# A change to a kernel

A Trainium2 kernel in raw Bass. Each change is traced through the code before it is run; then its result is given, and at the end why.

## The inputs

From the reference program:

~~~python
kernel_name = 'mk_adaln_d1_jaxref_r4_592ea4'
~~~

The reference program's inputs, by name, type and shape:

~~~text
L0_attn_x: float32 [8, 1024, 256]
L0_attn_w_down_q: float32 [128, 256]
L0_attn_w_down_kv: float32 [128, 256]
L0_attn_w_up_q: float32 [1024, 128]
L0_attn_w_up_k: float32 [1024, 128]
L0_attn_w_up_v: float32 [1024, 128]
L0_attn_w_out: float32 [256, 1024]
L0_attn_ln_scale: float32 [256]
L0_attn_ln_bias: float32 [256]
L0_ffn_W1: float32 [1024, 256]
L0_ffn_b1: float32 [1024]
L0_ffn_W2: float32 [256, 1024]
L0_ffn_b2: float32 [256]
L0_ffn_scale: float32 []
L0_c: float32 [8, 256]
L0_wmod: float32 [256, 1536]
~~~

## The kernel

This version passes the check below. Parts that the changes do not touch are left out, as marked.

~~~python
from contextlib import ExitStack
import concourse.bass as bass
from concourse import mybir
B, S, D = 8, 1024, 256
H, DH = 16, 64
R = 128
HID = 1024
P = 128
NP = H // 2
NT = S // P
KD = D // P
NH = HID // P
HALF = 512
NHALF = S // HALF
TPH = HALF // P
LORA = 4
EPS = 1e-5
SCALE = DH ** -0.5
M_RING = 3
M_PROJ, M_SUM, M_MAX, M_ROW = 8, 2, 4 * NT, 2
M_PREP = M_PROJ + M_MAX + M_ROW
M_STEP = M_PREP + M_SUM
M_BEFORE = M_PREP
M_LAST = M_PREP + (NP - 2) * M_STEP
M_FIN = M_LAST + M_SUM
M_OUT = M_FIN + M_SUM
M_PROJ0 = M_OUT + NT // 2
M_LORA = M_PROJ0 + M_PROJ
M_TAIL = M_LORA + 4
QUARTERS = NT // 2
M_ALL = M_TAIL + M_MAX + M_ROW + QUARTERS
T_RING = 3
T_TR, T_C, T_V = 4, 4, 2 * NT
T_A = T_TR + T_C + T_V
T_PAIR = 4 * NT
T_NEXT = NP * T_PAIR
T_TR2 = T_NEXT + T_A
T_FFN = T_TR2 + T_TR
T_ALL = T_FFN + QUARTERS * NH // 2
TAIL = [("ffn1", 0), ("max", 0, 6), ("ffn1", 1), ("max", 6, 12), ("ffn2", 0), ("max", 12, 18),
# ... lines 41 to 48 left out
P_RING = 8
ADDS = 4 * (NT - 1)
PV = 2 * NT
def b_given(n):
    return not (isinstance(n, int) and n == 0)
def build(nc, x, w_pair, w_v, w_down, w_out, w1, w2, ln_cols, b1_cols, b2, lora_scale,
          c_cols, w_mod, rope, ident_in, diag_in, out):
    f32, f32r = mybir.dt.float32, mybir.dt.float32r
    ALU, ACT, AX = mybir.AluOpType, mybir.ActivationFunctionType, mybir.AxisListType
    mod_d = nc.dram_tensor("mod_rows", [B, 6 * D], f32, kind="Internal").ap()
    base_d = nc.dram_tensor("first_base", [P, NT, D], f32, kind="Internal").ap()
    inv_d = nc.dram_tensor("inverse_sums", [2, S], f32, kind="Internal").ap()
    ctx = ExitStack()
    with ctx:
        def sb(name, shape, dt=f32, stack=ctx):
            return stack.enter_context(nc.sbuf_tensor(name, shape, dt))
        def sem(name):
            return ctx.enter_context(nc.semaphore(name))
        ident = sb("ident", [P, P])
        ones = sb("ones", [P, P])
        diag = sb("diag", [NT, NT])
# ... lines 70 to 76 left out
        cos_sin = sb("cos_sin", [P, 2, S])
# ... lines 78 to 83 left out
        VS = sb("VS", [P, NP, S])
        wp = [sb(f"wp{u}", [P, 4, P]) for u in range(2)]
        sums = sb("sums", [P, S])
# ... lines 87 to 90 left out
        mv = sb("mv", [P, NT, 2])
        ve = sb("ve", [P, NT])
        rstd = sb("rstd", [P, NT])
        mxp = sb("mxp", [P, 2 * NT, 2])
        mx = sb("mx", [P, 2 * NT])
        sodd = sb("sodd", [P, KD, 2 * LORA])
        T2m = [[sb(f"T2m{u}{h}", [P, S], f32r) for h in range(2)] for u in range(2)]
        T2s = [[sb(f"T2s{u}{h}", [P, S], f32r) for h in range(2)] for u in range(2)]
        def shared(*layouts):
            made = []
            for n, layout in enumerate(layouts):
                stack = ctx if n == len(layouts) - 1 else ExitStack()
                made += [sb(name, shape, dt, stack) for name, shape, dt in layout]
                if n < len(layouts) - 1:
                    stack.close()
            return made
# ... lines 107 to 122 left out
        nbuf, rot = shared([("nbuf", [P, NT, D], f32)], [("rot", [P, 2, S], f32)])
        obuf, tmp = shared([("obuf", [P, 2, 2, D], f32)], [("tmp", [P, 2, HALF], f32)])
# ... lines 125 to 128 left out
        MB = [ctx.enter_context(nc.psum_tensor(f"M{i}", [P, HALF], f32)) for i in range(M_RING)]
        TB = [ctx.enter_context(nc.psum_tensor(f"T{i}", [P, HALF], f32)) for i in range(T_RING)]
        OB = [ctx.enter_context(nc.psum_tensor(f"O{i}", [P, HALF], f32)) for i in range(2)]
# ... lines 132 to 138 left out
        m_used = sem("m_used")
        t_ready = sem("t_ready")
        t_used = sem("t_used")
        rope_done = sem("rope_done")
        hi_done = sem("hi_done")
        lo_done = sem("lo_done")
        max_done = sem("max_done")
# ... lines 146 to 166 left out
        stored = [sem(f"stored{i}") for i in range(2)]
        LOADS = 11
        block = ctx.enter_context(nc.Block())
        def steps(eng, b, step):
            step(8 * b, 0, 0, True, False)
            with eng.Fori(0, (NP - 2) // 2) as i:
                for r in (1, 2):
                    step(8 * b + (2 * i + r), 2 * i + r, r % 2, True, True)
            step(8 * b + NP - 1, NP - 1, (NP - 1) % 2, False, True)
        def m_at(b, offset):
            return M_BEFORE + b * M_ALL + offset
        def m_base(b, p):
            if isinstance(p, int) and p == 0:
                return m_at(b, 0)
            return m_at(b, M_PREP + (p - 1) * M_STEP)
        def t_at(b, offset):
            return T_A + b * T_ALL + offset
        @block.sync
        def _(sp):
            for dst, src in ((ident[:, :], ident_in), (diag[:, :], diag_in), (ln_t[:, :], ln_cols),
# ... lines 187 to 189 left out
                             (cos_sin[:, :, :], rope), (wo[:, :, :], w_out), (wd[:, :, :, :], w_down)):
                sp.dma_start(dst, src).then_inc(const_in, 16)
            sp.wait_ge(rows_done, 3)
            for i in range(2):
                half = slice(i * B // 2, (i + 1) * B // 2)
                sp.dma_start(mod_d[half, :], modr[half, :]).then_inc(stored[i], 16)
            for i in range(2):
                sp.wait_ge(stored[i], 16)
            def finish(g, m_sums):
                sp.wait_ge(m_used, m_sums)
                for h in range(2):
                    sp.dma_start(cs[:, h, :], sums[64 * h:64 * h + 1, :]).then_inc(cs_in, 16)
                sp.wait_ge(inv_done, g)
                for h in range(2):
                    sp.dma_start(inv_d[h, :].rearrange("(p j) -> p j", p=P), rc[:, h, :]).then_inc(inv_out, 16)
                sp.wait_ge(inv_out, 32 * g)
                for h in range(2):
                    sp.dma_start(rb[64 * h:64 * h + 64, :], inv_d[h:h + 1, :].partition_broadcast(64))\
                        .then_inc(rb_in, 16)
            def load_a(b):
                sp.dma_start(xt[:, :, :], x[bass.ds(b, 1), :, :].rearrange("a (t p) d -> p (a t) d", p=P))\
                    .then_inc(x_in, 16)
                for m in range(3):
                    sp.dma_start(mod_a[:, m:m + 1, :],
                                 mod_d[bass.ds(b, 1), m * D:(m + 1) * D].partition_broadcast(P))\
                        .then_inc(x_in, 16)
                sp.dma_start(wv[:, :], w_v).then_inc(wv_in, 16)
                sp.dma_start(wp[0][:, :, :], w_pair[0]).then_inc(wp_in[0], 16)
            def load_b(b):
                sp.dma_start(xres[:, :, :], base_d).then_inc(base_in, 16)
                for j, m in enumerate((2, 5)):
                    sp.dma_start(mod_b[:, j:j + 1, :],
                                 mod_d[bass.ds(b, 1), m * D:(m + 1) * D].partition_broadcast(P))\
                        .then_inc(base_in, 16)
# ... lines 224 to 230 left out
            with sp.Fori(0, B) as b:
                after = (b + 1) % B
                def step(g, p, u, prep, fin):
                    if prep:
                        if fin:
                            sp.wait_ge(pv_done, PV * g - PV + 1)
                        sp.dma_start(wp[1 - u][:, :, :], w_pair[bass.ds(p + 1, 1), :, :, :]
                                     .rearrange("a p k n -> p (a k) n")).then_inc(wp_in[1 - u], 16)
                        if fin:
                            sp.wait_ge(pv_done, PV * g)
                        sp.dma_start(Vp[1 - u][:, :, :], VS[:, bass.ds(p + 1, 1), :]).then_inc(v_in[1 - u], 16)
                    else:
                        sp.wait_ge(pv_done, PV * g)
                        load_a(after)
                    if fin:
                        finish(g, m_base(b, p) + (M_PROJ if prep else 0) + M_SUM)
                steps(sp, b, step)
                sp.wait_ge(modulated, 4 * b + 8)
                sp.dma_start(base_d, xt[:, :, :]).then_inc(base_out, 16)
                sp.wait_ge(pv_done, PV * 8 * b + PV * NP)
                sp.wait_ge(add_done, ADDS * 8 * b + ADDS * NP)
                sp.dma_start(w1_sb[:, :, :], w1).then_inc(wc_in, 16)
                sp.dma_start(w2_sb[:, :, :], w2).then_inc(wc_in, 16)
                finish(8 * b + NP, m_at(b, M_OUT))
                for w in range(QUARTERS):
# ... lines 256 to 259 left out
                    sp.dma_start(out[bass.ds(b, 1), 2 * w * P:2 * (w + 1) * P, :]
                                 .rearrange("a (t p) d -> p (a t) d", p=P), obuf[:, w % 2, :, :])\
                        .then_inc(stored[w % 2], 16)
                sp.wait_ge(base_out, 16 * b + 32)
                load_b(after)
            for i in range(2):
                sp.wait_ge(stored[i], 16 + 32 * B)
            sp.wait_ge(base_in, 48 * (B + 1))
            sp.wait_ge(v_in[0], 16 * (4 * B + 1))
        @block.tensor
        def _(pe):
# ... lines 271 to 283 left out
            def m_bank(base, j):
                pe.wait_ge(m_used, base if j < M_RING else base + (j - M_RING + 1))
                return MB[j % M_RING]
            def t_bank(base, j):
                if j >= T_RING:
                    pe.wait_ge(t_used, base + (j - T_RING + 1))
                elif not (isinstance(base, int) and base == 0):
                    pe.wait_ge(t_used, base)
                return TB[j % T_RING]
            def transposes(base, j, src):
                k, half = j // NHALF, j % NHALF
                bank = t_bank(base, j)
                for c in range(TPH):
                    mm = pe.transpose(bank[:, c * P:(c + 1) * P],
                                      src[:, TPH * half + c, k * P:(k + 1) * P], ident[:, :])
                mm.then_inc(t_ready, 1)
            def low_rank(base):
                for j in range(T_TR):
                    transposes(base, j, nbuf)
                pe.wait_ge(t_used, base + T_TR)
                for j in range(T_C):
                    kind, half = j // 2, j % 2
                    bank = t_bank(base + T_TR, j)
                    for k in range(KD):
                        mm = pe.matmul(bank[:, :], wd[:, k, kind, :], hT[:, k, half * HALF:(half + 1) * HALF],
                                       start=(k == 0), stop=(k == KD - 1))
                    mm.then_inc(t_ready, 1)
            def v_of(base):
                pe.wait_ge(t_used, base)
                for j in range(T_V):
                    t, f = j // 2, j % 2
                    pe.matmul(t_bank(base, j)[:, :], cT[:, 1, t * P:(t + 1) * P], wv[:, f * HALF:(f + 1) * HALF],
                              start=True, stop=True).then_inc(t_ready, 1)
            def proj(base, j, g, u):
                if j == 0:
                    pe.wait_ge(wp_in[u], 8 * (g - u) + 16)
                kind, half, swap = j // 4, j // 2 % 2, j % 2
                pe.matmul(m_bank(base, j)[:, :], wp[u][:, 2 * kind + swap, :],
                          cT[:, kind, half * HALF:(half + 1) * HALF],
                          start=True, stop=True).then_inc(m_ready, 1)
            def scores_max(base, j, n, g, u):
                if n == 0:
                    pe.wait_ge(hi_done, 8 * g + 8)
                    pe.wait_ge(lo_done, 4 * g + 2)
                h, t, half = n // (2 * NT), n // 2 % NT, n % 2
                pe.matmul(m_bank(base, j)[:, :], T1m[u][h][:, t * P:(t + 1) * P],
                          T1s[u][h][:, half * HALF:(half + 1) * HALF],
                          start=True, stop=True).then_inc(m_ready, 1)
            def max_rows(base, j, h, g):
                pe.wait_ge(max_done, g + 1)
                pe.transpose(m_bank(base, j)[0:NT, 0:P], mx[:, h * NT:(h + 1) * NT], ident[:, :])\
                    .then_inc(m_ready, 1)
            def sum_rows(base, j, half, g, u):
                pe.wait_ge(add_done, ADDS * g + ADDS)
                bank = m_bank(base, j)
                for h in range(2):
                    mm = pe.matmul(bank[64 * h:64 * h + 64, :], ones[:, 0:64],
                                   acc[:, u, h, half * HALF:(half + 1) * HALF], start=True, stop=True)
                mm.then_inc(m_ready, 1)
            pe.wait_ge(modulated, 4)
            low_rank(0)
            pe.wait_ge(wv_in, 16)
            v_of(T_TR + T_C)
            for j in range(M_PROJ):
                proj(0, j, 0, 0)
            for n in range(M_MAX):
                scores_max(0, M_PROJ + n, n, 0, 0)
            for h in range(2):
                max_rows(0, M_PROJ + M_MAX + h, h, 0)
            with pe.Fori(0, B) as b:
                def step(g, p, u, prep, fin):
                    mb, tb = m_base(b, p), t_at(b, p * T_PAIR)
                    n0 = 0
                    work = []
                    if prep:
                        work += [(n // 2, proj, (mb, n, g + 1, 1 - u)) for n in range(M_PROJ)]
                        n0 += M_PROJ
                    if fin:
                        work += [(4 + n, sum_rows, (mb, n0 + n, n, g - 1, 1 - u)) for n in range(M_SUM)]
                        n0 += M_SUM
                    if prep:
                        work += [(6 + n // 4, scores_max, (mb, n0 + n, n, g + 1, 1 - u)) for n in range(M_MAX)]
                        work += [(15, max_rows, (mb, n0 + M_MAX + h, h, g + 1)) for h in range(2)]
                    def values(i):
                        half, k = i // NT, i % NT
                        pe.wait_ge(t_used, tb + 2 * i + 2)
                        if k == 0 and fin:
                            pe.wait_ge(o_used, 2 * g - 1 + half)
                        if i == 0:
                            pe.wait_ge(v_in[u], 8 * (g - u) + 16)
                        for h in range(2):
                            mm = pe.matmul(OB[half][64 * h:64 * h + 64, :], Vp[u][:, k, 64 * h:64 * h + 64],
                                           Pt[:, (2 * i + h) % P_RING, :], start=(k == 0), stop=(k == NT - 1))
                        mm.then_inc(pv_done, 1)
                    pe.wait_ge(lo_done, 4 * g + 4)
                    for i in range(2 * NT):
                        half, k = i // NT, i % NT
                        for h in range(2):
                            if i == 0:
                                pe.wait_ge(m_used, mb - 1 + h if fin else mb)
                            bank = t_bank(tb, 2 * i + h)
                            q = slice(half * HALF, (half + 1) * HALF)
                            kk = slice(k * P, (k + 1) * P)
                            pe.matmul(bank[:, :], T1s[u][h][:, kk], T1m[u][h][:, q], start=True, stop=False)
                            pe.matmul(bank[:, :], T2s[u][h][:, kk], T2m[u][h][:, q], start=False, stop=True)\
                                .then_inc(t_ready, 1)
                        if i:
                            values(i - 1)
                        for at, what, args in work:
                            if at == i:
                                what(*args)
                    values(2 * NT - 1)
                steps(pe, b, step)
                pe.wait_ge(modulated, 4 * b + 8)
                low_rank(t_at(b, T_NEXT))
                for n in range(M_SUM):
                    sum_rows(m_at(b, M_FIN), n, n, 8 * b + NP - 1, (NP - 1) % 2)
                pe.wait_ge(norm_done, 8 * b + NP)
                for w in range(NT // 2):
                    bank = m_bank(m_at(b, M_OUT), w)
# ... lines 404 to 408 left out
                pe.wait_ge(wv_in, 16 * b + 32)
                v_of(t_at(b, T_NEXT + T_TR + T_C))
                for j in range(M_PROJ):
                    proj(m_at(b, M_PROJ0), j, 8 * b + 8, 0)
                pe.wait_ge(normed, 3 * NT * b + 5 * NT)
                for j in range(T_TR):
                    transposes(t_at(b, T_TR2), j, n2buf)
                for j in range(4):
                    g, k = j // 2, j % 2
                    pe.wait_ge(spread_done, KD * b + k + 1)
                    pe.matmul(m_bank(m_at(b, M_LORA), j)[:, :], ones[:, :], D_sb[:, k, LORA * g:LORA * (g + 1), :],
                              start=True, stop=True).then_inc(m_ready, 1)
                mt, j = m_at(b, M_TAIL), 0
                for what, *n in TAIL:
                    if what == "ffn1":
                        q, = n
                        pe.wait_ge(m_used, m_at(b, M_LORA + 2))
                        for f in range(0, NH, 2):
                            bank = t_bank(t_at(b, T_FFN), q * NH // 2 + f // 2)
# ... lines 428 to 457 left out
            def empty(base, j):
                act.wait_ge(t_ready, base + j + 1)
                return TB[j % T_RING]
            def take_low_rank(base):
                for j in range(T_TR):
                    k, half = j // NHALF, j % NHALF
                    act.activation(hT[:, k, half * HALF:(half + 1) * HALF], empty(base, j)[:, :], ACT.Identity,
                                   bias=ln_t[:, KD + k:KD + k + 1], scale=ln_t[:, k:k + 1]).then_inc(t_used, 1)
                for j in range(T_C):
                    kind, half = j // 2, j % 2
                    act.activation(cT[:, kind, half * HALF:(half + 1) * HALF], empty(base + T_TR, j)[:, :],
                                   ACT.Copy).then_inc(t_used, 1)
            def take_v(base):
                for j in range(T_V):
                    t, f = j // 2, j % 2
                    act.activation(VS[:, f * NP // 2:(f + 1) * NP // 2, t * P:(t + 1) * P],
                                   empty(base, j)[:, :].rearrange("p (f n) -> p f n", n=P),
                                   ACT.Copy).then_inc(t_used, 1)
            def high(n, g, u):
                if n % 4 == 0:
                    act.wait_ge(rope_done, 4 * g + 2 + 2 * (n // 4))
                h = n % 2 if n < 4 else n // 2 % 2
                src = rot[64 * h:64 * h + 64, n // 4, :]
                if n < 4:
                    dst = T1m[u][h][0:64, :] if n < 2 else T2m[u][h][64:128, :]
                else:
                    dst = T1s[u][h][0:64, :] if n % 2 == 0 else T1s[u][h][64:128, :]
                act.activation(dst, src, ACT.Copy).then_inc(hi_done, 1)
# ... lines 486 to 491 left out
                def output(half, g, p):
                    act.wait_ge(pv_done, PV * g + NT * (half + 1))
                    act.activation(VS[:, bass.ds(p, 1), half * HALF:(half + 1) * HALF],
                                   OB[half][:, :].rearrange("p (a n) -> p a n", a=1), ACT.Copy).then_inc(o_used, 1)
                def step(g, p, u, prep, fin):
                    tb = t_at(b, p * T_PAIR)
                    for j in range(T_PAIR):
                        half, k, h = j // (2 * NT), j // 2 % NT, j % 2
                        bank = empty(tb, j)
                        if fin or j >= P_RING:
                            act.wait_ge(pv_done, PV * g + (j - P_RING) // 2 + 1)
                            i = (j - P_RING) // 2
                            ih, ik = i // NT, i % NT
                            act.wait_ge(add_done, ADDS * g + 2 * (NT - 1) * ih + 2 * max(ik - 1, 0) + h + 1)
                        act.activation(Pt[:, j % P_RING, :], bank[:, :], ACT.Exp, scale=SCALE).then_inc(t_used, 1)
                        if fin and j == 3:
                            output(1, g - 1, p - 1)
                        if j == 19:
                            output(0, g, p)
                        if prep and 6 <= j < 14:
                            high(j - 6, g + 1, 1 - u)
# ... lines 513 to 534 left out
        def _(pool):
            pool.memset(ones[:, :], 1.0).then_inc(const_set, 1)
            pool.memset(neg_half[:, :], -0.5).then_inc(const_set, 1)
            for u in range(2):
                for h in range(2):
                    pool.memset(T2m[u][h][0:64, :].bitcast(f32), 0.0).then_inc(const_set, 1)
                    pool.memset(T2s[u][h][0:64, :].bitcast(f32), 0.0).then_inc(const_set, 1)
            pool.wait_ge(const_set, 10)
            for u in range(2):
                for h in range(2):
                    pool.memset(T2s[u][h][0:NT, :].bitcast(f32), 1.0).then_inc(const_set, 1)
            def inverse_root(n):
                pool.wait_ge(var_done, n + 1)
                pool.tensor_tensor(rstd[:, :], ve[:, :], neg_half[:, :], ALU.pow).then_inc(rstd_done, 1)
            inverse_root(0)
            inverse_root(1)
            with pool.Fori(0, B) as b:
                def step(g, p, u, prep, fin):
                    tb = t_at(b, p * T_PAIR)
                    for i in range(2 * NT):
                        half, k = i // NT, i % NT
                        if not prep and i in (5, 10):
                            inverse_root(3 * b + 2 + i // 10)
                        for h in range(2):
                            if k == 0:
                                continue
                            n = 2 * (NT - 1) * half + 2 * (k - 1) + h
                            j = 2 * i + h
                            pool.wait_ge(t_used, tb + j + 1)
                            if k > 1:
                                pool.wait_ge(add_done, ADDS * g + n - 1)
                            sl = acc[:, u, h, half * HALF:(half + 1) * HALF]
                            pool.tensor_tensor(sl, Pt[:, (j - 2) % P_RING, :] if k == 1 else sl,
                                               Pt[:, j % P_RING, :], ALU.add).then_inc(add_done, 1)
                steps(pool, b, step)
                inverse_root(3 * b + 4)
        @block.vector
        def _(dve):
            dve.wait_ge(const_in, 16 * LOADS)
            dve.wait_ge(exp_c, 1)
            dve.tensor_scalar(e_c[:, :], e_c[:, :], 1.0, None, ALU.add).then_inc(setup, 1)
            dve.wait_ge(setup, 1)
            dve.reciprocal(silu_c[:, :], e_c[:, :]).then_inc(setup, 1)
            dve.wait_ge(setup, 2)
            dve.tensor_tensor(silu_c[:, :], silu_c[:, :], c_sb[:, :], ALU.mult).then_inc(silu_done, 1)
            dve.wait_ge(mod_mm, 1)
            for n in range(3):
# ... lines 582 to 600 left out
            def layer_norm(ln, src, dst):
                for t in range(NT):
                    dve.bn_stats(stats[:, t, :], src[:, t, :]).then_inc(stats_done, 1)
                dve.wait_ge(stats_done, NT * ln + NT)
                me, qe, mo, qo = (stats[:, :, i] for i in (1, 2, 4, 5))
                dve.tensor_tensor(mv[:, :, 0], me, mo, ALU.add).then_inc(merged, 1)
                dve.tensor_tensor(mv[:, :, 1], me, mo, ALU.subtract).then_inc(merged, 1)
                dve.tensor_tensor(ve[:, :], qe, qo, ALU.add).then_inc(merged, 1)
                dve.wait_ge(merged, 6 * ln + 3)
                dve.tensor_scalar(mv[:, :, 0], mv[:, :, 0], 0.5, None, ALU.mult).then_inc(merged, 1)
                dve.scalar_tensor_tensor(out=mv[:, :, 1], in0=mv[:, :, 1], scalar=0.25, in1=mv[:, :, 1],
                                         op0=ALU.mult, op1=ALU.mult).then_inc(merged, 1)
                dve.tensor_scalar(ve[:, :], ve[:, :], 1.0 / D, EPS, ALU.mult, ALU.add).then_inc(merged, 1)
                dve.wait_ge(merged, 6 * ln + 6)
                dve.tensor_tensor(ve[:, :], ve[:, :], mv[:, :, 1], ALU.add).then_inc(var_done, 1)
                dve.wait_ge(rstd_done, ln + 1)
                for t in range(NT):
                    dve.tensor_scalar(dst[:, t, :], src[:, t, :], mv[:, t, 0:1], rstd[:, t:t + 1],
                                      ALU.subtract, ALU.mult).then_inc(normed, 1)
            def row(rows, j, n=NT):
                return rows[:, j:j + 1, :].broadcast_to([P, n, D])
            def first_norm(n):
                dve.wait_ge(x_in, 64 * n + 64)
                layer_norm(3 * n - 1 if b_given(n) else 0, xt, hbuf)
                dve.wait_ge(normed, 24 * n if b_given(n) else 8)
                dve.tensor_tensor(hbuf[:, :, :], hbuf[:, :, :], row(mod_a, 1), ALU.mult).then_inc(modulated, 1)
                dve.wait_ge(modulated, 4 * n + 1)
                dve.tensor_tensor(hbuf[:, :, :], hbuf[:, :, :], row(mod_a, 0), ALU.add).then_inc(modulated, 1)
                dve.wait_ge(modulated, 4 * n + 2)
            def second_norm(n):
                layer_norm(3 * n if b_given(n) else 1, hbuf, nbuf)
                dve.wait_ge(normed, 24 * n + 8 if b_given(n) else 16)
                dve.tensor_tensor(hbuf[:, :, :], hbuf[:, :, :], row(mod_a, 2), ALU.mult).then_inc(modulated, 1)
                dve.wait_ge(modulated, 4 * n + 3)
                dve.tensor_tensor(xt[:, :, :], xt[:, :, :], hbuf[:, :, :], ALU.add).then_inc(modulated, 1)
            def filled(base, j):
                dve.wait_ge(m_ready, base + j + 1)
                return MB[j % M_RING]
            def rotate(base, g):
                for j in range(M_PROJ):
                    kind, half, swap = j // 4, j // 2 % 2, j % 2
                    sl = slice(half * HALF, (half + 1) * HALF)
                    dst = tmp[:, half, :] if swap else rot[:, kind, sl]
                    dve.tensor_tensor(dst, filled(base, j)[:, :], cos_sin[:, swap, sl], ALU.mult)\
                        .then_inc(m_used, 1)
                    if swap:
                        dve.wait_ge(m_used, base + j + 1)
                        dve.tensor_tensor(rot[:, kind, sl], rot[:, kind, sl], tmp[:, half, :], ALU.add)\
                            .then_inc(rope_done, 1)
            def low(n, g, u):
                h, kind = n % 2, n // 2
                dve.wait_ge(hi_done, 8 * g + (1, 4, 5, 8)[n])
                rows = slice(64 * h, 64 * h + 64)
                high = (T1m[u][0], T2m[u][1], T1s[u][0], T1s[u][1])[n][rows, :]
                dst = (T1m if kind == 0 else T2s)[u][h][64:128, :]
                dve.tensor_tensor(dst, rot[rows, kind, :], high.bitcast(f32), ALU.subtract)\
                    .then_inc(lo_done, 1)
            def maxima(base, j, n):
                dve.tensor_reduce(mxp[:, n // 2, n % 2:n % 2 + 1], filled(base, j)[:, :], AX.X, ALU.max)\
                    .then_inc(m_used, 1)
            def rows_of_maxima(base, j, g, u):
                dve.wait_ge(m_used, base + j)
                dve.tensor_reduce(mx[:, :], mxp[:, :, :], AX.X, ALU.max).then_inc(max_done, 1)
                for h in range(2):
                    bank = filled(base, j + h)
                    dve.tensor_tensor(T2m[u][h][0:NT, :].rearrange("t (a n) -> t a n", n=P),
                                      bank[0:NT, 0:P].rearrange("t (a n) -> t a n", a=1)
                                      .broadcast_to([NT, NT, P]),
                                      diag[:, :].rearrange("t (a n) -> t a n", n=1)
                                      .broadcast_to([NT, NT, P]), ALU.mult).then_inc(m_used, 1)
            def take_sums(base, j):
                for half in range(NHALF):
                    dve.tensor_copy(sums[:, half * HALF:(half + 1) * HALF], filled(base, j + half)[:, :])\
                        .then_inc(m_used, 1)
            def invert(g):
                dve.wait_ge(cs_in, 32 * g)
                dve.reciprocal(rc[:, :, :], cs[:, :, :]).then_inc(inv_done, 1)
            def normalise(g, p):
                dve.wait_ge(rb_in, 32 * g)
                dve.wait_ge(o_used, 2 * g)
                sl = VS[:, bass.ds(p, 1), :]
                dve.tensor_tensor(sl, sl, rb[:, :].rearrange("p (a n) -> p a n", a=1), ALU.mult)\
                    .then_inc(norm_done, 1)
            first_norm(0)
            second_norm(0)
            rotate(0, 0)
            for n in range(4):
                low(n, 0, 0)
            for n in range(M_MAX):
                maxima(0, M_PROJ + n, n)
            rows_of_maxima(0, M_PROJ + M_MAX, 0, 0)
            with dve.Fori(0, B) as b:
                def step(g, p, u, prep, fin):
                    mb = m_base(b, p)
                    j = 0
                    if prep:
                        if not fin:
                            for i in range(2):
                                dve.wait_ge(stored[i], 32 * b + 16)
                        rotate(mb, g + 1)
                        j += M_PROJ
                    else:
                        first_norm(b + 1)
                    if fin:
                        take_sums(mb, j)
                        j += M_SUM
                    if prep:
                        low(0, g + 1, 1 - u)
                        low(1, g + 1, 1 - u)
                        for n in range(M_MAX):
                            maxima(mb, j + n, n)
                            if n in (3, 7):
                                low(2 + n // 7, g + 1, 1 - u)
                            if fin and n == 11:
                                invert(g)
                            if fin and n == 23:
                                normalise(g, p - 1)
                        rows_of_maxima(mb, j + M_MAX, g + 1, 1 - u)
                    else:
                        invert(g)
                        second_norm(b + 1)
                        normalise(g, p - 1)
# ... lines 723 to 729 left out
                for w in range(NT // 2):
# ... lines 731 to 733 left out
                    dve.tensor_tensor(obuf[:, w % 2, :, :], bank[:, :].rearrange("p (t d) -> p t d", d=D),
                                      row(mod_b, 0, 2), ALU.mult).then_inc(m_used, 1)
                    dve.wait_ge(m_used, mo + w + 1)
                    sl = xres[:, 2 * w:2 * w + 2, :]
                    dve.tensor_tensor(sl, sl, obuf[:, w % 2, :, :], ALU.add).then_inc(x1_done, 1)
                dve.wait_ge(x1_done, 4 * b + 4)
                layer_norm(3 * b + 4, xres, n2buf)
                rotate(m_at(b, M_PROJ0), 8 * b + 8)
                dve.wait_ge(t_used, t_at(b, T_TR2 + T_TR))
                dve.tensor_scalar(sodd[:, :, :], h3T[:, :, 2:2 + 4 * LORA:2], ls_bc[:, 0:1], None, ALU.mult)\
                    .then_inc(odd_done, 1)
                for k in range(KD):
                    dve.tensor_tensor(D_sb[:, k, :, :],
                                      ident[:, :].rearrange("p (a n) -> p a n", a=1)
                                      .broadcast_to([P, 2 * LORA, P]),
                                      h3T[:, k, 1:1 + 4 * LORA:2].rearrange("p (a n) -> p a n", n=1)
                                      .broadcast_to([P, 2 * LORA, P]), ALU.mult).then_inc(spread_done, 1)
                dve.wait_ge(odd_done, b + 1)
                dve.wait_ge(wc_in, 32 * b + 32)
# ... lines 753 to 771 left out
                for what, *n in TAIL:
                    if what == "ffn2":
                        w, = n
                        o = obuf[:, w % 2, :, :]
                        if w >= 2:
                            dve.wait_ge(stored[w % 2], 16 + 32 * b + 16 * (w // 2))
                        bank = filled(mt, j)
                        j += 1
                        dve.tensor_tensor(o, bank[:, :].rearrange("p (t d) -> p t d", d=D),
                                          b2_bc[:, :].rearrange("p (a d) -> p a d", a=1).broadcast_to([P, 2, D]),
                                          ALU.add).then_inc(m_used, 1)
                        dve.wait_ge(m_used, mt + j)
                        dve.tensor_tensor(o, o, row(mod_b, 1, 2), ALU.mult).then_inc(gated, 1)
                        dve.wait_ge(gated, 4 * b + w + 1)
                        dve.tensor_tensor(o, o, xres[:, 2 * w:2 * w + 2, :], ALU.add).then_inc(out_ready, 1)
                    elif what == "max":
                        for m in range(*n):
                            maxima(mt, j, m)
                            j += 1
                    elif what == "rows":
                        rows_of_maxima(mt, j, 8 * b + 8, 0)
                        j += 2
def kernel(**inputs):
    import numpy as np
    import concourse.bacc as bacc
    from concourse.bass_utils import run_bass_kernel_spmd
    a = {n.removeprefix("L0_"): np.asarray(v) for n, v in inputs.items()}
    inv_freq = 1.0 / 10000.0 ** (np.arange(0, DH, 2, dtype=np.float32) / DH)
    freqs = np.outer(np.arange(S, dtype=np.float32), inv_freq)
    cos = np.concatenate([np.cos(freqs), np.cos(freqs)], -1)[:, ::2].T
    sin = np.concatenate([np.sin(freqs), np.sin(freqs)], -1)[:, ::2].T
    signed = np.stack([-sin, sin], 1)
    rope = np.stack([np.tile(np.repeat(cos, 2, 0), (2, 1)),
                     np.tile(signed.reshape(DH, S), (2, 1))], 1).astype(np.float32)
    def pairs(w):
        return w.reshape(NP, P, R).transpose(0, 2, 1)
    def swapped(w):
        return w.reshape(-1, 2, R)[:, ::-1, :].reshape(w.shape)
    def tiles(w):
        return w.reshape(-1, P, w.shape[1]).transpose(1, 0, 2)
    wq, wk = a["attn_w_up_q"], a["attn_w_up_k"]
    arrays = {
        "x": a["attn_x"],
        "w_pair": np.stack([pairs(wq), pairs(swapped(wq)), pairs(wk), pairs(swapped(wk))], 2),
        "w_v": a["attn_w_up_v"].T,
        "w_down": np.stack([tiles(a["attn_w_down_q"].T), tiles(a["attn_w_down_kv"].T)], 2),
        "w_out": tiles(a["attn_w_out"].T),
        "w1": tiles(a["ffn_W1"].T),
        "w2": tiles(a["ffn_W2"].T),
        "ln_cols": np.concatenate([a["attn_ln_scale"].reshape(KD, P), a["attn_ln_bias"].reshape(KD, P)]).T,
        "b1_cols": a["ffn_b1"].reshape(NH, P).T,
        "b2": a["ffn_b2"].reshape(1, D),
        "lora_scale": a["ffn_scale"].reshape(1, 1),
        "c_cols": tiles(a["c"].T).reshape(P, KD * B),
        "w_mod": tiles(a["wmod"]),
        "rope": rope,
        "ident_in": np.eye(P, dtype=np.float32),
        "diag_in": -np.eye(NT, dtype=np.float32),
    }
    nc = bacc.Bacc("TRN2", target_bir_lowering=False, num_devices=1)
    args, sent = {}, {}
    for name, v in arrays.items():
        v = np.ascontiguousarray(v)
        sent[f"in_{name}"] = v
        args[name] = nc.dram_tensor(f"in_{name}", v.shape, mybir.dt.from_np(v.dtype), kind="ExternalInput").ap()
    args["out"] = nc.dram_tensor("out_0", (B, S, D), mybir.dt.float32, kind="ExternalOutput").ap()
    build(nc, **args)
    return run_bass_kernel_spmd(nc, [sent], core_ids=[0]).results[0]["out_0"]
~~~

## The check

Each version is built for the chip and then run in the instruction-level simulator with its race detector on. The run must end, and the outputs must be finite and agree with the reference within bounds. A version can fail by a data race, a semaphore race, a deadlock, NaN or inf, wrong values, a read of memory that it has not written, or a refusal by the build. The simulator fills memory that was never written with NaN and refuses most reads of bytes that still belong to an earlier tile.

## Change 1, to the kernel above

~~~diff
--- before.py
+++ after.py
@@ -18,11 +18,21 @@
 SCALE = DH ** -0.5
 M_RING = 3
 M_PROJ, M_SUM, M_MAX, M_ROW = 8, 2, 4 * NT, 2
-M_PREP = M_PROJ + M_MAX + M_ROW
-M_STEP = M_PREP + M_SUM
-M_BEFORE = M_PREP
-M_LAST = M_PREP + (NP - 2) * M_STEP
-M_FIN = M_LAST + M_SUM
+def step_units(prep, fin):
+    units = []
+    if prep:
+        units += [(n // 2, "proj", n) for n in range(M_PROJ)]
+    if fin:
+        units += [((0, 1, 1, 2, 2, 3, 3, 3, 4, 4, 4, 4, 5, 5, 5, 5)[n], "max2", n) for n in range(M_MAX // 2)]
+        units += [(6, "rows2", 0)] + [(6 + n, "sum", n) for n in range(M_SUM)]
+    if prep:
+        units += [(7 + n * 7 // 16, "max1", n) for n in range(M_MAX // 2)]
+        units += [(15, "rows1", 0)]
+    return sorted(units, key=lambda unit: unit[0])
+M_FIRST, M_STEP = len(step_units(True, False)), len(step_units(True, True))
+M_BEFORE = M_PROJ + M_MAX + M_ROW
+M_LAST = M_FIRST + (NP - 2) * M_STEP
+M_FIN = M_LAST + len(step_units(False, True))
 M_OUT = M_FIN + M_SUM
 M_PROJ0 = M_OUT + NT // 2
 M_LORA = M_PROJ0 + M_PROJ
@@ -91,8 +101,8 @@
         mv = sb("mv", [P, NT, 2])
         ve = sb("ve", [P, NT])
         rstd = sb("rstd", [P, NT])
-        mxp = sb("mxp", [P, 2 * NT, 2])
-        mx = sb("mx", [P, 2 * NT])
+        mxp = sb("mxp", [P, NHALF, NT, 2])
+        mx = sb("mx", [P, NHALF, NT])
         sodd = sb("sodd", [P, KD, 2 * LORA])
         T2m = [[sb(f"T2m{u}{h}", [P, S], f32r) for h in range(2)] for u in range(2)]
         T2s = [[sb(f"T2s{u}{h}", [P, S], f32r) for h in range(2)] for u in range(2)]
@@ -178,7 +188,9 @@
         def m_base(b, p):
             if isinstance(p, int) and p == 0:
                 return m_at(b, 0)
-            return m_at(b, M_PREP + (p - 1) * M_STEP)
+            return m_at(b, M_FIRST + (p - 1) * M_STEP)
+        def last_sum(prep):
+            return 1 + max(n for n, (_, what, _) in enumerate(step_units(prep, True)) if what == "sum")
         def t_at(b, offset):
             return T_A + b * T_ALL + offset
         @block.sync
@@ -243,7 +255,7 @@
                         sp.wait_ge(pv_done, PV * g)
                         load_a(after)
                     if fin:
-                        finish(g, m_base(b, p) + (M_PROJ if prep else 0) + M_SUM)
+                        finish(g, m_base(b, p) + last_sum(prep))
                 steps(sp, b, step)
                 sp.wait_ge(modulated, 4 * b + 8)
                 sp.dma_start(base_d, xt[:, :, :]).then_inc(base_out, 16)
@@ -314,10 +326,10 @@
                     t, f = j // 2, j % 2
                     pe.matmul(t_bank(base, j)[:, :], cT[:, 1, t * P:(t + 1) * P], wv[:, f * HALF:(f + 1) * HALF],
                               start=True, stop=True).then_inc(t_ready, 1)
-            def proj(base, j, g, u):
-                if j == 0:
+            def proj(base, j, n, g, u):
+                if n == 0:
                     pe.wait_ge(wp_in[u], 8 * (g - u) + 16)
-                kind, half, swap = j // 4, j // 2 % 2, j % 2
+                kind, half, swap = n // 4, n // 2 % 2, n % 2
                 pe.matmul(m_bank(base, j)[:, :], wp[u][:, 2 * kind + swap, :],
                           cT[:, kind, half * HALF:(half + 1) * HALF],
                           start=True, stop=True).then_inc(m_ready, 1)
@@ -325,13 +337,14 @@
                 if n == 0:
                     pe.wait_ge(hi_done, 8 * g + 8)
                     pe.wait_ge(lo_done, 4 * g + 2)
-                h, t, half = n // (2 * NT), n // 2 % NT, n % 2
+                part, h, t, half = n // (2 * NT), n // NT % 2, n // 2 % TPH, n % 2
+                t += TPH * part
                 pe.matmul(m_bank(base, j)[:, :], T1m[u][h][:, t * P:(t + 1) * P],
                           T1s[u][h][:, half * HALF:(half + 1) * HALF],
                           start=True, stop=True).then_inc(m_ready, 1)
-            def max_rows(base, j, h, g):
-                pe.wait_ge(max_done, g + 1)
-                pe.transpose(m_bank(base, j)[0:NT, 0:P], mx[:, h * NT:(h + 1) * NT], ident[:, :])\
+            def max_rows(base, j, part, g):
+                pe.wait_ge(max_done, 2 * g + part + 1)
+                pe.transpose(m_bank(base, j)[0:NT, 0:P], mx[:, part, :], ident[:, :])\
                     .then_inc(m_ready, 1)
             def sum_rows(base, j, half, g, u):
                 pe.wait_ge(add_done, ADDS * g + ADDS)
@@ -345,7 +358,7 @@
             pe.wait_ge(wv_in, 16)
             v_of(T_TR + T_C)
             for j in range(M_PROJ):
-                proj(0, j, 0, 0)
+                proj(0, j, j, 0, 0)
             for n in range(M_MAX):
                 scores_max(0, M_PROJ + n, n, 0, 0)
             for h in range(2):
@@ -353,17 +366,21 @@
             with pe.Fori(0, B) as b:
                 def step(g, p, u, prep, fin):
                     mb, tb = m_base(b, p), t_at(b, p * T_PAIR)
-                    n0 = 0
-                    work = []
-                    if prep:
-                        work += [(n // 2, proj, (mb, n, g + 1, 1 - u)) for n in range(M_PROJ)]
-                        n0 += M_PROJ
-                    if fin:
-                        work += [(4 + n, sum_rows, (mb, n0 + n, n, g - 1, 1 - u)) for n in range(M_SUM)]
-                        n0 += M_SUM
-                    if prep:
-                        work += [(6 + n // 4, scores_max, (mb, n0 + n, n, g + 1, 1 - u)) for n in range(M_MAX)]
-                        work += [(15, max_rows, (mb, n0 + M_MAX + h, h, g + 1)) for h in range(2)]
+                    units = step_units(prep, fin)
+                    rows2 = [what for _, what, _ in units].index("rows2") if fin else 0
+                    def work(j, what, n):
+                        if what == "proj":
+                            proj(mb, j, n, g + 1, 1 - u)
+                        elif what == "sum":
+                            sum_rows(mb, j, n, g - 1, 1 - u)
+                        elif what == "max1":
+                            scores_max(mb, j, n, g + 1, 1 - u)
+                        elif what == "max2":
+                            scores_max(mb, j, M_MAX // 2 + n, g, u)
+                        elif what == "rows1":
+                            max_rows(mb, j, 0, g + 1)
+                        else:
+                            max_rows(mb, j, 1, g)
                     def values(i):
                         half, k = i // NT, i % NT
                         pe.wait_ge(t_used, tb + 2 * i + 2)
@@ -378,9 +395,11 @@
                     pe.wait_ge(lo_done, 4 * g + 4)
                     for i in range(2 * NT):
                         half, k = i // NT, i % NT
+                        if i == 0:
+                            pe.wait_ge(m_used, mb)
+                        if i == NT and fin:
+                            pe.wait_ge(m_used, mb + rows2 + 1)
                         for h in range(2):
-                            if i == 0:
-                                pe.wait_ge(m_used, mb - 1 + h if fin else mb)
                             bank = t_bank(tb, 2 * i + h)
                             q = slice(half * HALF, (half + 1) * HALF)
                             kk = slice(k * P, (k + 1) * P)
@@ -389,9 +408,9 @@
                                 .then_inc(t_ready, 1)
                         if i:
                             values(i - 1)
-                        for at, what, args in work:
+                        for j, (at, what, n) in enumerate(units):
                             if at == i:
-                                what(*args)
+                                work(j, what, n)
                     values(2 * NT - 1)
                 steps(pe, b, step)
                 pe.wait_ge(modulated, 4 * b + 8)
@@ -409,7 +428,7 @@
                 pe.wait_ge(wv_in, 16 * b + 32)
                 v_of(t_at(b, T_NEXT + T_TR + T_C))
                 for j in range(M_PROJ):
-                    proj(m_at(b, M_PROJ0), j, 8 * b + 8, 0)
+                    proj(m_at(b, M_PROJ0), j, j, 8 * b + 8, 0)
                 pe.wait_ge(normed, 3 * NT * b + 5 * NT)
                 for j in range(T_TR):
                     transposes(t_at(b, T_TR2), j, n2buf)
@@ -553,8 +572,8 @@
                     tb = t_at(b, p * T_PAIR)
                     for i in range(2 * NT):
                         half, k = i // NT, i % NT
-                        if not prep and i in (5, 10):
-                            inverse_root(3 * b + 2 + i // 10)
+                        if not prep and i in (9, 14):
+                            inverse_root(3 * b + 2 + i // 14)
                         for h in range(2):
                             if k == 0:
                                 continue
@@ -636,17 +655,16 @@
             def filled(base, j):
                 dve.wait_ge(m_ready, base + j + 1)
                 return MB[j % M_RING]
-            def rotate(base, g):
-                for j in range(M_PROJ):
-                    kind, half, swap = j // 4, j // 2 % 2, j % 2
-                    sl = slice(half * HALF, (half + 1) * HALF)
-                    dst = tmp[:, half, :] if swap else rot[:, kind, sl]
-                    dve.tensor_tensor(dst, filled(base, j)[:, :], cos_sin[:, swap, sl], ALU.mult)\
-                        .then_inc(m_used, 1)
-                    if swap:
-                        dve.wait_ge(m_used, base + j + 1)
-                        dve.tensor_tensor(rot[:, kind, sl], rot[:, kind, sl], tmp[:, half, :], ALU.add)\
-                            .then_inc(rope_done, 1)
+            def rotate(base, j, n):
+                kind, half, swap = n // 4, n // 2 % 2, n % 2
+                sl = slice(half * HALF, (half + 1) * HALF)
+                dst = tmp[:, half, :] if swap else rot[:, kind, sl]
+                dve.tensor_tensor(dst, filled(base, j)[:, :], cos_sin[:, swap, sl], ALU.mult)\
+                    .then_inc(m_used, 1)
+                if swap:
+                    dve.wait_ge(m_used, base + j + 1)
+                    dve.tensor_tensor(rot[:, kind, sl], rot[:, kind, sl], tmp[:, half, :], ALU.add)\
+                        .then_inc(rope_done, 1)
             def low(n, g, u):
                 h, kind = n % 2, n // 2
                 dve.wait_ge(hi_done, 8 * g + (1, 4, 5, 8)[n])
@@ -656,18 +674,21 @@
                 dve.tensor_tensor(dst, rot[rows, kind, :], high.bitcast(f32), ALU.subtract)\
                     .then_inc(lo_done, 1)
             def maxima(base, j, n):
-                dve.tensor_reduce(mxp[:, n // 2, n % 2:n % 2 + 1], filled(base, j)[:, :], AX.X, ALU.max)\
+                part, m = n // (2 * NT), n % (2 * NT)
+                dve.tensor_reduce(mxp[:, part, m // 2, m % 2:m % 2 + 1], filled(base, j)[:, :], AX.X, ALU.max)\
                     .then_inc(m_used, 1)
-            def rows_of_maxima(base, j, g, u):
+            def rows_of_maxima(base, j, part, u):
                 dve.wait_ge(m_used, base + j)
-                dve.tensor_reduce(mx[:, :], mxp[:, :, :], AX.X, ALU.max).then_inc(max_done, 1)
+                dve.tensor_reduce(mx[:, part, :], mxp[:, part, :, :], AX.X, ALU.max).then_inc(max_done, 1)
+                bank = filled(base, j)
                 for h in range(2):
-                    bank = filled(base, j + h)
-                    dve.tensor_tensor(T2m[u][h][0:NT, :].rearrange("t (a n) -> t a n", n=P),
-                                      bank[0:NT, 0:P].rearrange("t (a n) -> t a n", a=1)
-                                      .broadcast_to([NT, NT, P]),
-                                      diag[:, :].rearrange("t (a n) -> t a n", n=1)
-                                      .broadcast_to([NT, NT, P]), ALU.mult).then_inc(m_used, 1)
+                    wrote = dve.tensor_tensor(T2m[u][h][0:NT, part * HALF:(part + 1) * HALF]
+                                              .rearrange("t (a n) -> t a n", n=P),
+                                              bank[0:NT, 0:P].rearrange("t (a n) -> t a n", a=1)
+                                              .broadcast_to([NT, TPH, P]),
+                                              diag[:, TPH * h:TPH * (h + 1)].rearrange("t (a n) -> t a n", n=1)
+                                              .broadcast_to([NT, TPH, P]), ALU.mult)
+                wrote.then_inc(m_used, 1)
             def take_sums(base, j):
                 for half in range(NHALF):
                     dve.tensor_copy(sums[:, half * HALF:(half + 1) * HALF], filled(base, j + half)[:, :])\
@@ -683,40 +704,45 @@
                     .then_inc(norm_done, 1)
             first_norm(0)
             second_norm(0)
-            rotate(0, 0)
+            for n in range(M_PROJ):
+                rotate(0, n, n)
             for n in range(4):
                 low(n, 0, 0)
             for n in range(M_MAX):
                 maxima(0, M_PROJ + n, n)
-            rows_of_maxima(0, M_PROJ + M_MAX, 0, 0)
+            for part in range(2):
+                rows_of_maxima(0, M_PROJ + M_MAX + part, part, 0)
             with dve.Fori(0, B) as b:
                 def step(g, p, u, prep, fin):
                     mb = m_base(b, p)
-                    j = 0
-                    if prep:
-                        if not fin:
-                            for i in range(2):
-                                dve.wait_ge(stored[i], 32 * b + 16)
-                        rotate(mb, g + 1)
-                        j += M_PROJ
-                    else:
-                        first_norm(b + 1)
-                    if fin:
-                        take_sums(mb, j)
-                        j += M_SUM
-                    if prep:
-                        low(0, g + 1, 1 - u)
-                        low(1, g + 1, 1 - u)
-                        for n in range(M_MAX):
-                            maxima(mb, j + n, n)
+                    if not fin:
+                        for i in range(2):
+                            dve.wait_ge(stored[i], 32 * b + 16)
+                    for j, (_, what, n) in enumerate(step_units(prep, fin)):
+                        if what == "proj":
+                            rotate(mb, j, n)
+                        elif what == "sum":
+                            dve.tensor_copy(sums[:, n * HALF:(n + 1) * HALF], filled(mb, j)[:, :])\
+                                .then_inc(m_used, 1)
+                        elif what == "max2":
+                            maxima(mb, j, M_MAX // 2 + n)
+                        elif what == "rows2":
+                            rows_of_maxima(mb, j, 1, u)
+                        elif what == "max1":
+                            if n == 0:
+                                low(0, g + 1, 1 - u)
+                                low(1, g + 1, 1 - u)
+                            maxima(mb, j, n)
                             if n in (3, 7):
                                 low(2 + n // 7, g + 1, 1 - u)
-                            if fin and n == 11:
+                            if fin and n == 5:
                                 invert(g)
-                            if fin and n == 23:
+                            if fin and n == 12:
                                 normalise(g, p - 1)
-                        rows_of_maxima(mb, j + M_MAX, g + 1, 1 - u)
-                    else:
+                        else:
+                            rows_of_maxima(mb, j, 0, 1 - u)
+                    if not prep:
+                        first_norm(b + 1)
                         invert(g)
                         second_norm(b + 1)
                         normalise(g, p - 1)
@@ -738,7 +764,8 @@
                     dve.tensor_tensor(sl, sl, obuf[:, w % 2, :, :], ALU.add).then_inc(x1_done, 1)
                 dve.wait_ge(x1_done, 4 * b + 4)
                 layer_norm(3 * b + 4, xres, n2buf)
-                rotate(m_at(b, M_PROJ0), 8 * b + 8)
+                for n in range(M_PROJ):
+                    rotate(m_at(b, M_PROJ0), n, n)
                 dve.wait_ge(t_used, t_at(b, T_TR2 + T_TR))
                 dve.tensor_scalar(sodd[:, :, :], h3T[:, :, 2:2 + 4 * LORA:2], ls_bc[:, 0:1], None, ALU.mult)\
                     .then_inc(odd_done, 1)
@@ -789,8 +816,9 @@
                             maxima(mt, j, m)
                             j += 1
                     elif what == "rows":
-                        rows_of_maxima(mt, j, 8 * b + 8, 0)
-                        j += 2
+                        for part in range(2):
+                            rows_of_maxima(mt, j, part, 0)
+                            j += 1
 def kernel(**inputs):
     import numpy as np
     import concourse.bacc as bacc
~~~

### Trace

1. Hunks in order.
- Constants: `step_units` lists each step's M units; `M_FIRST`, `M_STEP`, `M_LAST`, `M_FIN` are derived from it.
- `mxp` becomes [P,2,8,2] and `mx` becomes [P,2,8].
- `m_base` uses `M_FIRST`. `last_sum` feeds SP's `finish`.
- PE: `proj` splits slot j from index n; `scores_max` is ordered by query half; `max_rows` takes `part` and waits for `max_done` 2g+part+1. The step uses `units`, and two `m_used` waits replace the old one.
- Pool: `inverse_root` moves to i = 9 and 14.
- DVE: `rotate`, `maxima` and `rows_of_maxima` work per unit. `first_norm` moves behind the sums in the last step. The tail handles rows in two parts.

2. Counts. The first step has 8+16+1 = 25 units, a middle step 8+16+1+2+16+1 = 44, the last 16+1+2 = 19. The old counts were 42, 44 and 2. Both first+last sums are 44, so `M_FIN`, `M_OUT` and everything after keep their values. `M_BEFORE` = 42 matches the prologue's 8+32+2. Users of these later offsets in omitted lines see the same numbers.

3. Middle-step order (stable sort): i=0 p0 p1 x0; i=1 p2 p3 x1 x2; i=2 p4 p5 x3 x4; i=3 p6 p7 x5 x6 x7; i=4 x8-11; i=5 x12-15; i=6 rows2 (slot 24), sum0 (25); i=7 sum1 (26), max1 0-2; max1 ends at i=13; rows1 (43) at i=15. PE and DVE both enumerate this list, so the slots agree. Each unit gives one `m_ready` and one `m_used`. `m_bank` for j≥3 waits for base+j-2, so slot j-3 has been consumed. For j<3 it waits for base.

4. Are the maxima rows right? n gives part n//16, h n//8%2, tile 4·part + n//2%4. `maxima` stores m//2 = 4h+tile%4. For n=27: part 1, h 1, tile 5, half 1, stored in column 5. The transpose puts it in row 5. For h=1, `diag[:, 4:8]` has -1 at row 5 for a=1, which is columns 512+128..., tile 5. The other rows receive signed zeros. `T2s` rows 0:8 are ones, so -max enters exactly once. Shapes are [8,4,128] on all three operands; one input is PSUM, one SBUF.

5. `max_done`: the prologue gives 1 and 2. Step g with `fin` gives rows2 = 2g+2, then rows1 = 2g+3 = 2(g+1)+1. The step without `fin` starts at 2g+2 because the tail (for batch 0, the prologue) did both parts. Last step: 16b+16; tail 16b+17 and 16b+18. PE's waits are these values. PE's tail call is in omitted lines; its visible signature still takes four arguments.

6. Can half 1 of the scores read `T2m[u][h]` before rows2 writes it? PE at i==8 waits for `mb + rows2 + 1`, i.e. mb+25, which rows2 increments. While rows2 writes columns 512:1024, PE reads `q` = 0:512, which is disjoint. Part 0 was written by the previous step's rows1, the last unit, covered by `pe.wait_ge(m_used, mb)`. The batch's first pair has both parts from the tail (for batch 0, from the prologue) before mb. The old contents of half 1 were read two steps back, and DVE's `filled` for max2 waits on PE work issued later; the matmuls complete in order.

7. Only the h=1 write carries `then_inc`. Is the h=0 write into `T2m[u][0]` covered? The Trainium skill's PSUM page calls the VectorE queue strict FIFO, and its VectorE page says the next op does not normally start until the pipe empties, while warning that a following same-engine read can be stale. No DVE op here reads `T2m[u][0]`. PE reads it after the second op completes, a full op later. The bank's release is covered similarly. This rests on in-order VectorE completion, so it is the thinnest point.

8. `T1m[u]` and `T1s[u]` are now also read by max2 in step g. They are rewritten by `high` in step g+1 at j≥6, after `act.wait_ge(t_ready, ...)` for that step's scores, issued on PE after all max2 matmuls. `low` waits for `hi_done`, inheriting this. max2 skips the n==0 waits, but `lo_done` 4g+4 precedes it, and `hi_done` was reached through max1 n=0 of the step before.

9. Cycle in a middle step? PE at i=7 (max1 0) waits for `hi_done` 8(g+1)+8, hence ACT at j=13, whose scores PE issued at i=6. ACT's `high(0)` needs projections 0-3, done by i=1; `high(4)` at j=10 needs 4-7, done by i=3. `lo_done` needs DVE past sum1, issued before max1 0. Sums need the previous pair's `add_done`. DVE's low(2) and low(3) need only `hi_done` +5 and +8. No loop.

10. `rot` and `tmp`: interleaving x units between n and n+1 does not disturb them. The swap's wait `base+j+1` covers its product and the earlier `rot` write. Overwriting `rot` follows low(3), which waited for all eight `hi_done`. The `stored` wait stays ahead of the first `tmp` write.

11. `sums` chain: `last_sum(True)` = 27 and `last_sum(False)` = 19, each the slot after sum1. `invert(g)` at max1 n=5 waits for `cs_in` 32g, before the next step rewrites `sums`. `normalise` at n=12 still precedes the next `invert`, so `rb` is safe. SP's `inv_done` wait needs PE at i=9, whose inputs were already sent.

12. Last step: DVE does max2, rows2, sums, then `first_norm`. Pool at i=9 waits for `var_done` 3b+3, at i=14 for 3b+4; 9//14=0 and 14//14=1 give the right indices. DVE needs PE only to i=7 and `x_in`, which SP starts after `pv_done` PV·g. Pool's earlier adds are enough for i=7. `second_norm` follows `invert`, which needs `cs_in` only. No cycle. `nbuf` over `rot`: its last readers finished in the step before.

13. `acc`: sums now read at i=6 and 7, still `acc[:, 1-u]`; Pool rewrites that half only in the next step after a `t_used` wait that follows PE.

14. Forecast: no fault is found. The riskiest new access is rows2's write of `T2m[u]` half 1 during the pair's own scores, closed by `pe.wait_ge(m_used, mb + rows2 + 1)`. The residual doubt is the unsignalled h=0 write and the omitted lines. A pass is expected.

Verdict before the run: it passes the check (chance of passing: 82 in 100).

### Result

The version passed the check.

## Why change 1 passed

A near version deadlocked:

~~~text
DeadlockException: Deadlock detected!
simulate(): machine quiescent with 15 timeline(s) still parked — deadlock:
  Core 0: DVE waits for PL, PL waits for ACT, ACT waits for PE, PE waits for DVE.
  The program has branches, so an instruction said to be still to come may never run.
  Core 0: DVE is stuck at I-5902 (TensorScalarPtr, kernel.py:637): rstd_done (Sem135) i
~~~

From that version to this one:

~~~diff
--- before.py
+++ after.py
@@ -573,6 +573,6 @@
                     for i in range(2 * NT):
                         half, k = i // NT, i % NT
-                        if not prep and i in (5, 10):
-                            inverse_root(3 * b + 2 + i // 10)
+                        if not prep and i in (9, 14):
+                            inverse_root(3 * b + 2 + i // 14)
                         for h in range(2):
                             if k == 0:
@@ -719,6 +719,4 @@
                         for i in range(2):
                             dve.wait_ge(stored[i], 32 * b + 16)
-                    if not prep:
-                        first_norm(b + 1)
                     for j, (_, what, n) in enumerate(step_units(prep, fin)):
                         if what == "proj":
@@ -745,4 +743,5 @@
                             rows_of_maxima(mb, j, 0, 1 - u)
                     if not prep:
+                        first_norm(b + 1)
                         invert(g)
                         second_norm(b + 1)
~~~

The order of `first_norm(b + 1)` and the last step's M units is the place that could most easily have broken. DVE now consumes all 19 units of the last step, and only then waits for Pool in `layer_norm`.

In the near version `first_norm(b + 1)` came first, and DVE parked at `dve.wait_ge(rstd_done, ln + 1)`, the `rstd_done` of the message. PE issues x0 at i=0, x1 and x2 at i=1, and at i=2 x3 in slot 3. Its `m_bank` waits for `m_used` ≥ mb+1, which the parked DVE never gives. So `t_ready` stops at tb+6 and ACT's `t_used` likewise. Pool must pass i=3, where `pool.wait_ge(t_used, tb + j + 1)` asks for tb+7, before its `inverse_root` at i=5. This closes the printed ring DVE, PL, ACT, PE.

Before the change the last step had only two M units, both sums. They fit the three-bank ring and needed no early DVE consumption.

In the passing version PE gets past i=7 and Pool reaches i=9 while DVE waits for none of Pool's `inverse_root` calls; the adds by Pool that ACT needs for this come before i=9. By count, moving Pool's call to i=9 alone would leave the ring, and (5, 10) with the late norm would not form it; neither was run. The rule comes from the code's waits, and the message confirms it.

The trace in hindsight. The forecast was right. Step 12 decided it: it traced `first_norm` behind the sums, Pool's waits at i=9 and 14, and DVE's need of PE only up to i=7. Recounted, these hold, as do 25, 44 and 19 units, `last_sum` 27 and 19, and the `max_done` values of step 5. 

Step 12 did not say what an earlier `first_norm` would do, and step 14 named the rows2 write as riskiest, while the near run broke at the norm's place. The pass settles the tail call that step 5 left to omitted lines, as far as the simulator checks it. Step 7's unsignalled h=0 write passed the simulator, which settles nothing about the chip.

To carry over. When ring-buffered work is added to a step, check that its consumer does not first wait for an engine whose progress depends, through other engines, on the producer getting past the ring's depth; here three banks, reached at slot 3.
